# A change to a kernel

A Trainium2 kernel in raw Bass. Each change is traced through the code before it is run; then its result is given, and at the end why.

## The inputs

From the reference program:

~~~python
kernel_name = 'mk_prb_d2_jaxref_r4_b72f57'
~~~

The reference program's inputs, by name, type and shape:

~~~text
L0_attn_x: float32 [4, 512, 512]
L0_attn_Wq: float32 [512, 512]
L0_attn_bq: float32 [512]
L0_attn_Wk: float32 [512, 128]
L0_attn_bk: float32 [128]
L0_attn_Wv: float32 [512, 128]
L0_attn_bv: float32 [128]
L0_attn_Wo: float32 [128, 512]
L0_attn_bo: float32 [512]
L0_ffn_w_gate: float32 [512, 8]
L0_ffn_w1: float32 [8, 512, 1024]
L0_ffn_w3: float32 [8, 512, 1024]
L0_ffn_w2: float32 [8, 1024, 512]
L1_attn_w_qkv: float32 [512, 1536]
L1_attn_w_out: float32 [512, 512]
L1_ffn_w_fc: float32 [1280, 512]
L1_ffn_w_proj: float32 [512, 1280]
~~~

## The kernel

This version passes the check below. Parts that the changes do not touch are left out, as marked.

~~~python
from contextlib import ExitStack
import concourse.bass as bass
from concourse import mybir
F32 = mybir.dt.float32
F32R = mybir.dt.float32r
BF16 = mybir.dt.bfloat16
I32 = mybir.dt.int32
ACT = mybir.ActivationFunctionType
ALU = mybir.AluOpType
AX = mybir.AxisListType.X
P = 128
BATCH, SEQ, D = 4, 512, 512
TOKENS = BATCH * SEQ
KC = D // P
RT = SEQ // P
NT = TOKENS // P
HD = 32
HPG = P // HD
EXPERTS, TOPK, INNER = 8, 2, 1024
SOFTCAP = 30.0
HID = 1280
HM = HID // P
EPS = 1e-5
NEG = -1e30
SLOTS = 256
TILES = (TOPK * TOKENS + EXPERTS * (SLOTS - 1)) // SLOTS
FEWEST = -(-TOPK * TOKENS // SLOTS)
NSLOT = TILES * SLOTS
SC = NSLOT // P
CH = 4
CW = INNER // CH
CSUB = CW // P
UPW = KC * CW
CHW = 2 * UPW + CSUB * D
def chain(eng, sem, start):
    count = [0]
    def link(ins):
        count[0] += 1
        ins.then_inc(sem, 1)
        eng.wait_ge(sem, start + count[0])
    return link
def repeat(eng, n, body):
    body(0, True)
    with eng.Fori(1, n) as i:
        body(i, False)
def turns(eng, turn):
    turn(0, True, False)
    with eng.Fori(1, BATCH - 1) as i:
        turn(i, False, False)
    turn(BATCH - 1, False, True)
def one(ap, i, pattern):
    return ap[bass.ds(i, 1)].rearrange(pattern)
def build(nc, x, wq, bq, wk, bk, wv, bv, wo, bo, w_gate, w1, w3, w2, w_qkv, w_out, w_fc, w_proj, cos, sin, out):
    ctx = ExitStack()
    def dram(name, shape, dt=F32):
        return nc.dram_tensor(name, shape, dt).ap()
# ... lines 57 to 63 left out
    def sb(stack, name, shape, dt=F32, side="left"):
        return stack.enter_context(nc.sbuf_tensor(name, shape, dt, side=side))
    def ps(stack, name, shape, dt=F32):
        return stack.enter_context(nc.psum_tensor(name, shape, dt))
    def sem(name):
        return ctx.enter_context(nc.semaphore(name))
    stage_done = sem("stage_done")
    passed = sem("passed")
    def settle(eng):
        eng.sem_inc(passed, 1)
    def end(eng):
        eng.drain().then_inc(stage_done, 1)
    def begin(eng, k):
        if k:
            eng.wait_ge(stage_done, 5 * k)
# ... lines 79 to 121 left out
    SLABS = 8
    def ternary_signs(eng, low):
        link = chain(eng, sign_step, 0)
        width = HM * D // SLABS
        for m in range(2):
            raw_, sign = (t[:, m].rearrange("p a b -> p (a b)") for t in (tern_raw, tern_sign))
            for n in range(SLABS):
                c = slice(n * width, (n + 1) * width)
                link(eng.tensor_scalar(low[:], raw_[:, c], thr[:, m, 1:2], None, ALU.is_lt))
                link(eng.tensor_scalar(raw_[:, c], raw_[:, c], thr[:, m, 0:1], None, ALU.is_gt))
                link(eng.tensor_tensor(sign[:, c], raw_[:, c], low[:], ALU.subtract))
    def sign_block(k, c):
        m, n = divmod(k, HM)
        if m == 0:
            return tern_sign[:, 0, n, c * P:(c + 1) * P]
        flat = tern_sign[:, 1].rearrange("p a b -> p (a b)")
        return flat[:, c * HID + n * P:c * HID + (n + 1) * P]
    def sign_slice(k):
        m, n = divmod(k, HM)
        if m == 0:
            return fcT[:, :, n * P:(n + 1) * P]
        return projT[:, n, :].rearrange("p (c q) -> p c q", c=KC)
    LN_STEPS = 8
    def norm_buffers(stack, name):
        return dict(stats=sb(stack, name + "_stats", [P, RT, 6]), mv=sb(stack, name + "_mv", [P, RT, 2]),
                    var=sb(stack, name + "_var", [P, RT]), rstd=sb(stack, name + "_rstd", [P, RT]),
                    tmp=sb(stack, name + "_tmp", [P, RT]))
    def statistics(dve, src, ln, t):
        return dve.bn_stats(ln["stats"][:, t, :], src[:, t, :])
# ... lines 151 to 165 left out
    def normed(dve, src, dst, ln):
        for t in range(RT):
            last = dve.tensor_scalar(dst[:, t, :], src[:, t, :], ln["mv"][:, t, 0:1], ln["rstd"][:, t:t + 1],
                                     ALU.subtract, ALU.mult)
        return last
    def rows(ap):
        return ap.rearrange("(k p) n -> p k n", p=P)
    def weights0(W, strips, st):
        G = 4
# ... lines 175 to 184 left out
        def sp(eng):
            eng.dma_start(rq[:], rows(wq)).then_inc(w_in0, 16)
            eng.dma_start(rk[:], rows(wk)).then_inc(w_in0, 16)
            eng.dma_start(rv[:], rows(wv)).then_inc(w_in0, 16)
            eng.dma_start(rwo[:], wo).then_inc(w_in0, 16)
            row = "(o n) -> o n"
# ... lines 191 to 196 left out
        def pool(eng):
# ... lines 198 to 201 left out
            for r, s in ((rq[:].rearrange("p k n -> p (k n)"), qsum[:].rearrange("p k n -> p (k n)")),
                         (braw[:, 0:D], bsum[:])):
                heads = r.rearrange("p (h g d) -> p h g d", g=G, d=HD)
                total = s.rearrange("p (h d) -> p h d", d=HD)
                link(eng.tensor_tensor(total, heads[:, :, 0, :], heads[:, :, 1, :], ALU.add))
                for g in (2, 3):
                    link(eng.tensor_tensor(total, total, heads[:, :, g, :], ALU.add))
            def split_turned(src, name):
                a_hi, a_lo, b_hi, b_lo = (W[f"{name}{v}_{s}"] for v in "AB" for s in ("hi", "lo"))
                def halves(t):
                    flat = t[:].rearrange("p k n -> p (k n)") if len(t.shape) == 3 else t[:]
                    return flat.rearrange("p (h two i) -> p h two i", two=2, i=HD // 2)
                pairs = src.rearrange("p (h i two) -> p h two i", two=2, i=HD // 2)
# ... lines 215 to 220 left out
            def split(src, hi, lo):
                link(eng.tensor_copy(hi, src))
                link(eng.tensor_tensor(lo, src, hi.bitcast(F32), ALU.subtract))
# ... lines 224 to 234 left out
    def norm_stage(weights):
# ... lines 236 to 260 left out
        def x_of(b):
            return xin[:, bass.ds(b, 1)].rearrange("p a t d -> p (a t) d")
        def pool(eng):
            constants(eng)
            eng.iota(token[:], pattern=[[P, NT]], base=0, channel_multiplier=1,
                     allow_small_or_imprecise_dtypes=True)
            attend["pool"](eng)
# ... lines 268 to 273 left out
            def turn(b, first):
                eng.wait_ge(xn_ready, b + 1)
                eng.dma_start(one(xn_b, b, "a p t d -> (a p) t d"), xn[:]).then_inc(xn_stored, 16)
                eng.wait_ge(xtl_done, KC * b + KC)
                for s, t in enumerate((xth, xtl)):
                    eng.dma_start(one(xt0_d[s], b, "a p n -> (a p) n"),
                                  t[:].bitcast(F32).rearrange("p k n -> p (k n)")).then_inc(xt_stored, 16)
# ... lines 281 to 286 left out
        def act(eng):
            def root(b):
                eng.wait_ge(ln_step, LN_STEPS * b + 3)
                nc.scalar.activation(ln["rstd"][:], ln["var"][:], ACT.Sqrt).then_inc(sqrt_done, 1)
            def turn(b, first, last):
# ... lines 292 to 296 left out
                for k in range(KC):
                    eng.wait_ge(xt_done, KC * b + k + 1)
                    nc.scalar.copy(xth[:, k, :], xt_ps[:, k, :]).then_inc(xth_done, 1)
                eng.wait_ge(lgT_done, b + 1)
                if not first:
                    eng.wait_ge(lg_done, b)
                nc.scalar.copy(lgT[:], lgT_ps[0:EXPERTS, :]).then_inc(lgT_copied, 1)
                eng.wait_ge(lg_done, b + 1)
                nc.scalar.copy(logits[:].rearrange("p t e -> p (t e)")[:, bass.ds(b * (RT * EXPERTS), RT * EXPERTS)],
                               lg_ps[:]).then_inc(lg_copied, 1)
            root(0)
# ... lines 308 to 328 left out
            def stats(b):
                for t in range(RT):
                    last = statistics(eng, x_of(b), ln, t)
                layer_norm(eng, ln, ln_step, LN_STEPS * b, sqrt_done, b + 1, last)
# ... lines 333 to 344 left out
        def pe(eng):
            eng.wait_ge(const_done, 10)
            def turn(b, first, last):
# ... lines 348 to 354 left out
                if first:
                    eng.wait_ge(wg_split, 2)
                else:
                    eng.wait_ge(lgT_copied, b)
                for k in range(KC):
# ... lines 360 to 374 left out
    def route_stage():
# ... lines 376 to 405 left out
        def pool(eng):
            eng.iota(e_iota[:], pattern=[[0, NT], [1, EXPERTS]], base=0, channel_multiplier=0,
                     allow_small_or_imprecise_dtypes=True)
            eng.iota(e_below[:], pattern=[[0, NT], [1, EXPERTS]], base=-EXPERTS, channel_multiplier=0,
                     allow_small_or_imprecise_dtypes=True)
            eng.iota(steps[:], pattern=[[0, EXPERTS], [SLOTS, EXPERTS]], base=0, channel_multiplier=0,
                     allow_small_or_imprecise_dtypes=True)
            eng.iota(tile_i[:], pattern=[[1, TILES + 1], [0, EXPERTS]], base=0, channel_multiplier=0,
                     allow_small_or_imprecise_dtypes=True).then_inc(iota_done, 1)
        def act(eng):
            nc.scalar.activation(probs[:], logits[:], ACT.Tanh, scale=1.0 / SOFTCAP).then_inc(tanh_done, 1)
            eng.wait_ge(exp_ready, 1)
            nc.scalar.activation(probs[:], work[:], ACT.Exp, scale=SOFTCAP).then_inc(exp_done0, 1)
            for m in range(2):
                eng.wait_ge(tern_in[m], 16)
                for n in range(HM):
                    nc.scalar.activation(magnitude[:, n % 2], tern_raw[:, m, n], ACT.Abs,
                                         accum_out=sums[:, m, n:n + 1]).then_inc(abs_done, 1)
                    if HM * m + n:
                        eng.wait_ge(abs_done, HM * m + n)
        def pe(eng):
            eng.wait_ge(ahead_done, 1)
            flat = ahead[:].rearrange("p t e -> p (t e)")
            eng.matmul(rank_ps[:], before_b[:], chosen[:].rearrange("p t e -> p (t e)"), start=True, stop=False)
            eng.matmul(rank_ps[:], ones_b[:], flat[:, 0:NT * EXPERTS], start=False, stop=True)
            eng.matmul(count_ps[:], ones_b[:], flat[:, NT * EXPERTS:], start=True, stop=True).then_inc(rank_done, 1)
            eng.wait_ge(tot_done, 1)
            eng.matmul(tot_ps[:], ones[:], tot[:], start=True, stop=True).then_inc(sum_done, 1)
        def dve(eng):
            link = chain(eng, r_step, 0)
            def over_e(ap):
                return ap.unsqueeze(2).to_broadcast(shape)
# ... lines 438 to 489 left out
            eng.tensor_scalar(thr[:, :, 1], mean[:], -0.7, None, ALU.mult).then_inc(thr_done, 1)
        return dict(sp=lambda eng: early["xtl0"](eng), pool=pool, act=act, dve=dve, pe=pe)
    def expert_stage():
        st = ExitStack()
# ... lines 494 to 514 left out
        def last_of(eng):
            return eng.value_load(before_last[0:1, 0:1], min_val=FEWEST - 2, max_val=TILES - 2) + 1
        def between(eng, end_, turn):
            with eng.Fori(1, TILES) as i:
                with eng.If(i < end_):
                    turn(i)
# ... lines 521 to 524 left out
        def load(eng, e, c):
            r = c % 2
            for n, w in enumerate((w1_c, w3_c)):
                eng.dma_start(raw[:, r, n * UPW:(n + 1) * UPW].rearrange("p (k j) -> p k j", k=KC),
                              one(w, e, "a p k i -> (a p) k i")[:, :, c * CW:(c + 1) * CW]).then_inc(w_in[r], 16)
            eng.dma_start(raw[:, r, 2 * UPW:CHW].rearrange("p (s d) -> p s d", s=CSUB),
                          one(w2_c, e, "a c p s d -> (a c) p s d")[c]).then_inc(w_in[r], 16)
        def first_chunks(eng):
            e = eng.value_load(tile_expert[0:1, 0:1], min_val=0, max_val=EXPERTS - 1)
            for c in range(2):
                load(eng, e, c)
        early["experts"] = first_chunks
        def sp(eng):
            last = last_of(eng)
            def turn(i, first):
                e = eng.value_load(tile_expert[0:1, bass.ds(i, 1)], min_val=0, max_val=EXPERTS - 1)
                for c in range(CH):
                    if first and c < 2:
                        continue
                    eng.wait_ge(wlo_done, CH * i + c - 1)
                    load(eng, e, c)
            turn(0, True)
            between(eng, last + 1, lambda i: turn(i, False))
        def pool(eng):
            last = last_of(eng)
            def turn(i, first):
                if not first:
                    eng.wait_ge(xs_t, i)
                eng.tensor_copy(xidx[:], slot_token[:, bass.ds(2 * i, 2)]).then_inc(idx_done, 1)
                eng.wait_ge(idx_done, i + 1)
                settle(eng)
                for h in range(2):
                    eng.indirect_dma_start(out=xg[:, h, :], out_offset=None, in_=xn_d,
                                           in_offset=bass.IndirectOffsetOnAxis(ap=xidx[:, h:h + 1], axis=0)
                                           ).then_inc(x_in, 16)
                eng.wait_ge(x_in, 32 * i + 32)
            turn(0, True)
            between(eng, last + 1, lambda i: turn(i, False))
        def act(eng):
            def split(i, c):
                g, s, r = CH * i + c, c % CH, c % 2
                eng.wait_ge(w_in[r], 48 * (2 * i + c // 2 + 1))
                if not (isinstance(g, int) and g < CH):
                    eng.wait_ge(used, g - CH + 1)
                nc.scalar.copy(whi[:, s, :], raw[:, r, :]).then_inc(whi_done, 1)
            def xs_hi(i):
                eng.wait_ge(xs_t, i + 1)
                nc.scalar.copy(xth[:], x_ps[:]).then_inc(xsh_done, 1)
            def turn(i, first, last=False):
                for c in range(CH):
# ... lines 575 to 585 left out
            def y_rows(i, first):
                eng.wait_ge(used, CH * i + CH)
                nc.scalar.copy(ysb[:], y_ps[:]).then_inc(y_copied, 1)
                eng.wait_ge(y_copied, i + 1)
                eng.dma_start(one(y_t, i, "a p h d -> (a p) h d"), ysb[:]).then_inc(y_stored, 16)
# ... lines 591 to 594 left out
            def middle(i):
                turn(i, False)
                eng.wait_ge(y_stored, 16 * i)
                settle(eng)
# ... lines 599 to 605 left out
        def dve(eng):
            def split(i, c):
                g, s, r = CH * i + c, c % CH, c % 2
                eng.wait_ge(whi_done, g + 1)
                eng.tensor_tensor(wlo[:, s, :], raw[:, r, :], whi[:, s, :].bitcast(F32), ALU.subtract).then_inc(wlo_done, 1)
            def xs_lo(i):
                eng.wait_ge(xsh_done, i + 1)
                eng.tensor_tensor(xtl[:], x_ps[:], xth[:].bitcast(F32), ALU.subtract).then_inc(xsl_done, 1)
# ... lines 614 to 634 left out
            last = last_of(eng)
            between(eng, last, lambda i: turn(i, False))
            turn(last, False, last=True)
        def pe(eng):
            def rows_t(i, first):
                eng.wait_ge(x_in, 32 * i + 32)
                if not first:
                    eng.wait_ge(xsl_done, i)
                for k in range(KC):
                    for h in range(2):
                        last = eng.transpose(x_ps[:, k, h * P:(h + 1) * P], xg[:, h, k * P:(k + 1) * P], ident[:])
                last.then_inc(xs_t, 1)
# ... lines 647 to 693 left out
            last = last_of(eng)
            between(eng, last, lambda i: turn(i, False))
            turn(last, False, last=True)
        return dict(sp=sp, pool=pool, act=act, dve=dve, pe=pe)
    def mlp_stage(W):
# ... lines 699 to 701 left out
        WH = 2 * D
# ... lines 703 to 731 left out
        def x1_of(b):
            return x1[:, bass.ds(b, 1)].rearrange("p a t d -> p (a t) d")
        def w_half(t, b, h):
            return t[:, bass.ds(b, 1), h * WH:(h + 1) * WH].rearrange("p k n -> p (k n)")
        def sp(eng):
            def load_x(b):
                eng.dma_start(x1_of(b), one(r0_b, b, "a p t d -> (a p) t d")).then_inc(r0_in, 16)
            def load_w(b):
                eng.dma_start(raw[:, 0, :], one(qkv_k, b, "a p n -> (a p) n")[:, 0:WH]).then_inc(w_in1[0], 16)
                eng.dma_start(raw[:, 1, 0:D], one(qkv_k, b, "a p n -> (a p) n")[:, WH:]).then_inc(w_in1[1], 16)
                eng.dma_start(raw[:, 1, D:], one(out_k, b, "a p n -> (a p) n")).then_inc(w_in1[1], 16)
            def store_xt(b):
                eng.wait_ge(xtl_done, KC * b + KC)
                for s, t in enumerate((xth, xtl)):
                    eng.dma_start(one(xt1_d[s], b, "a p n -> (a p) n"),
                                  t[:].bitcast(F32).rearrange("p k n -> p (k n)")).then_inc(xt_stored, 16)
            def turn(b, first, last):
                if not last:
# ... lines 750 to 752 left out
                    store_xt(b + 1)
                else:
                    eng.wait_ge(xt_done, KC * BATCH)
                    eng.wait_ge(wlo_done, 2 * BATCH)
# ... lines 757 to 782 left out
            def gathered(b):
                for t in range(RT):
                    eng.wait_ge(yg_in[t], 16 * TOPK * (b + 1))
            def turn(b, first, last):
                if not last:
                    gather(b + 1)
                    gathered(b + 1)
                    settle(eng)
# ... lines 791 to 793 left out
        def act(eng):
            def root(b):
                eng.wait_ge(ln_step, LN_STEPS * b + 3)
                nc.scalar.activation(ln["rstd"][:], ln["var"][:], ACT.Sqrt).then_inc(sqrt_done, 1)
            def xt_hi(b, first=False):
                if not first:
                    eng.wait_ge(xt_stored, 32 * b)
                    eng.wait_ge(hid_done, HM * b)
                for k in range(KC):
                    eng.wait_ge(xt_done, KC * b + k + 1)
                    nc.scalar.copy(xth[:, k, :], xt_ps[k % 2][:]).then_inc(xth_done, 1)
            def turn(b, first, last):
                for m in range(HM):
# ... lines 807 to 814 left out
                    if m < 2:
                        h = m
                        eng.wait_ge(w_in1[h], 16 * (h + 1) * (b + 1))
                        nc.scalar.copy(w_half(W["hi"], b, h), raw[:, h, :]).then_inc(whi_done, 1)
                    if m == 6 and not last:
                        root(b + 1)
# ... lines 821 to 838 left out
            def moments(b, last):
                layer_norm(eng, ln, ln_step, LN_STEPS * b, sqrt_done, b + 1, last)
            def xt_lo(b, first=False):
                if not first:
                    eng.wait_ge(xt_stored, 32 * b)
                    eng.wait_ge(hid_done, HM * b)
                for k in range(KC):
                    eng.wait_ge(xth_done, KC * b + k + 1)
                    eng.tensor_tensor(xtl[:, k, :], xt_ps[k % 2][:], xth[:, k, :].bitcast(F32),
                                      ALU.subtract).then_inc(xtl_done, 1)
# ... lines 849 to 881 left out
        def pe(eng):
            def x_transposed(b, ks, first=False):
                eng.wait_ge(xn_ready, b + 1)
                for k in ks:
                    if not (first and k < 2):
                        eng.wait_ge(xtl_done, KC * b + k - 1)
                    for t in range(RT):
                        last = eng.transpose(xt_ps[k % 2][:, t * P:(t + 1) * P], xn[:, t, k * P:(k + 1) * P], ident[:])
                    last.then_inc(xt_done, 1)
            def turn(b, first, last):
                def hidden(m):
                    q, g = m % 2, HM * b + m
                    if not (first and m < 2):
                        eng.wait_ge(relu_done, g - 1)
                    for k in range(KC):
                        if m == 0:
                            eng.wait_ge(xtl_done, KC * b + k + 1)
                        for v in (xth, xtl):
                            end_ = eng.matmul(h_ps[q][:], fcT[:, k, m * P:(m + 1) * P], v[:, k, :],
                                              start=(k == 0 and v is xth), stop=(k == KC - 1 and v is xtl))
                    end_.then_inc(hid_done, 1)
                hidden(0)
                for m in range(HM):
# ... lines 905 to 907 left out
                    if not last and m >= HM - 2:
                        x_transposed(b + 1, (0, 1) if m == HM - 2 else (2, 3))
                    eng.wait_ge(hlo_done, HM * b + m + 1)
                    if m == 0 and not first:
# ... lines 912 to 920 left out
    WIDTH = [P * (i + 1) for i in range(RT)]
    ORDER = [3, 2, 0, 1]
    BANK_END = [0, 2, 2, 3]
    S_AT = [896, 1024, 512, 0]
    T_WIDTH = [SEQ - P * k for k in range(RT)]
    T_AT = [0, 512, 1024, 896]
    TRI = sum(WIDTH)
    def attention_stage(L, W, V_strip, groups, per_body, per_batch, rotated, xt_d, res_d, dst_d):
        NH = 4 * groups
        HB = 4 * per_body
        bodies = groups // per_body
        batches_per_body = per_body // per_batch if per_body >= per_batch else 1
        VW = P * per_batch
        XB = 1
        n_ = lambda t: f"{t}_{L}"
        st = ExitStack()
        if rotated:
            pth, ptl = (sb(st, n_(t), [P, 2, TRI], F32R) for t in ("pt_hi", "pt_lo"))
        xth = sb(st, n_("axt_hi"), [P, XB, KC, SEQ], F32R)
        xtl = sb(st, n_("axt_lo"), [P, XB, KC, SEQ], F32R)
        if V_strip is None:
            V_strip = strips(st, L)
        stacked = not rotated
        if stacked:
            plain = {w: sb(st, n_(w + "_hi_lo"), [P, 2, SEQ], F32R) for w in "qk"}
            stack = {w: sb(st, n_(w + "_stack"), [3 * HD, 2, HPG, SEQ], F32R) for w in "qk"}
            moved = {w: dram(n_(w + "_moved"), (P, 2, SEQ)) for w in "qk"}
            STACK = dict(q=(0, 0, 1), k=(0, 1, 0))
            moved_out = {w: sem(n_(w + "_moved_out")) for w in "qk"}
            stack_in = {w: sem(n_(w + "_stack_in")) for w in "qk"}
        else:
            qh, ql, kh, kl = (sb(st, n_(t), [P, 2, SEQ], F32R) for t in ("q_hi", "q_lo", "k_hi", "k_lo"))
        vf = sb(st, n_("v"), [P, RT, VW])
        vh, vl = V_strip
        probs = sb(st, n_("p"), [P, 2, TRI])
        if not rotated:
            pth, ptl = (sb(st, n_(t), [P, 2, TRI], F32R) for t in ("pt_hi", "pt_lo"))
        nmax = sb(st, n_("nmax"), [P, 2, RT])
        rsum = sb(st, n_("rsum"), [P, 2, RT, HPG])
        rinv = sb(st, n_("rinv"), [P, RT, HPG])
        oraw = sb(st, n_("o_raw"), [P, SEQ])
        on = sb(st, n_("o_rows"), [P, RT, P])
        oth = sb(st, n_("ot_hi"), [P, per_batch, SEQ], F32R)
        otl = sb(st, n_("ot_lo"), [P, per_batch, SEQ], F32R)
        res = sb(st, n_("res"), [P, 2, D])
        if rotated:
            ra, rb, rot = (sb(st, n_(t), [P, SEQ]) for t in ("ra", "rb", "rot"))
            low = sb(st, "tern_below", [P, HM * D // SLABS], BF16)
            zero = sb(st, "zero", [P, SLOTS])
            table = sb(st, "table", [SC, P])
            zero_done, table_zero, scattered, table_in, tail_zero = (
                sem(n) for n in ("zero_done", "table_zero", "scattered", "table_in", "tail_zero"))
        s_ps = ps(st, n_("s_ps"), [P, 3 * SEQ])
        t_ps = ps(st, n_("t_ps"), [P, 3 * SEQ])
        o_ps = ps(st, n_("o_ps"), [P, SEQ])
        pj = ps(st, n_("pj"), [P, SEQ])
        st.close()
        (s_done, max_done, exp_done, t_done, th_done, tl_done, pv_done, oraw_done, rinv_done, oh_done,
         vh_done, vl_done, pj_done, pj_free, qh_done, ql_done, ro_done) = (sem(n_(t)) for t in (
             "s_done", "max_done", "exp_done", "t_done", "th_done", "tl_done", "pv_done", "oraw_done", "rinv_done",
             "oh_done", "vh_done", "vl_done", "pj_done", "pj_free", "qh_done", "ql_done", "ro_done"))
        strips_zero = sem(n_("strips_zero"))
        xt_in = [sem(n_(f"axt_in{i}")) for i in range(XB)]
        res_in = [sem(n_(f"res_in{i}")) for i in range(2)]
        stored = [sem(n_(f"stored{i}")) for i in range(2)]
        SIGNS_AT = {5: 1, 7: 1, 8: 3, 9: 1, 11: 1, 12: 3, 13: 3, 14: 3, 15: 2, 16: 2}
        def jobs(s):
            out_ = []
            g, left = divmod(s - 6, HPG)
            ended = left == 0 and 0 <= g < groups
            if ended:
                out_ += [("rows", g, 0)]
            for back, parts in ((7, (0, 1)), (8, (2,)), (9, (3,))):
                g, left = divmod(s - back, 4)
                if left == 0 and 0 <= g < groups and (g + 1) % per_batch == 0:
                    out_ += [("out", g, t) for t in parts]
            g, j = s // 4 + 1, s % 4
            if 0 <= g < groups:
                fresh = g % per_batch == 0
                if rotated:
                    out_ += {0: [], 1: [("qA", g, 0), ("qB", g, 0)], 2: [("kA", g, 0), ("kB", g, 0)],
                             3: [("v", g, RT - 1)]}[j]
                else:
                    out_ += {0: [("q", g, 0)], 1: [("k", g, 0)], 2: [("v", g, 0), ("v", g, 1)] if fresh else [],
                             3: [("v", g, 2), ("v", g, 3)] if fresh else []}[j]
            if ended:
                out_ += [("back", (s - 6) // HPG, 0)]
            if rotated:
                before = sum(n for t, n in SIGNS_AT.items() if t < s)
                out_ += [("sign", before + n, 0) for n in range(SIGNS_AT.get(s, 0))]
                if s == NH:
                    out_ += [("table", 0, 0)]
            return out_
        number = {}
        for s in range(-4, NH + 6):
            for job in jobs(s):
                number[job] = len(number)
        uses = sum(len(jobs(s)) for s in range(HB, 2 * HB))
        class At:
            def __init__(self, i=None):
                self.i = i
            def __call__(self, value, per_body_):
                return value if self.i is None else value + per_body_ * (self.i - 1)
            def heads(self, v):
                return self(v, HB)
            def tiles(self, v):
                return self(v, RT * HB)
            def groups(self, v, times=1):
                return self(v, times * per_body)
            def jobs(self, v):
                return self(v, uses)
            def batches(self, v, times=1):
                return self(v, times * batches_per_body)
        def run(eng, step):
            for s in range(-4, HB):
                step(eng, s, At())
            if bodies > 2:
                with eng.Fori(1, bodies - 1) as i:
                    for s in range(HB, 2 * HB):
                        step(eng, s, At(i))
            for s in range(HB * (bodies - 1), NH + 6):
                step(eng, s, At())
        def last_out(g):
            before = ("out", g // per_batch * per_batch - 1, RT - 1)
            return number.get(before)
        def pe_jobs(eng, todo, at):
            for job in todo:
                what, g, t = job
                u = number[job]
                b = g // per_batch
                if u:
                    eng.wait_ge(pj_free, at.jobs(u))
                if what in ("q", "qA") and g % per_batch == 0:
                    eng.wait_ge(xt_in[b % XB], at.batches(32 * (b // XB + 1), 32 // XB))
                x_h, x_l = xth[:, b % XB], xtl[:, b % XB]
                if what == "sign":
                    m, n = divmod(g, HM)
                    eng.wait_ge(sign_step, 3 * SLABS * (m + 1))
                    for c in range(KC):
                        last = eng.transpose(pj[:].bitcast(BF16)[:, c * P:(c + 1) * P], sign_block(g, c), ident_b[:])
                    last.then_inc(pj_done, 1)
                    continue
                if what == "table":
                    eng.wait_ge(table_in, 16)
                    eng.transpose(pj[:, 0:SC], table[:], ident[0:SC, 0:SC]).then_inc(pj_done, 1)
                    continue
                if what in ("rows", "back"):
                    if what == "rows":
                        eng.wait_ge(oraw_done, at.groups(g + 1))
                    else:
                        eng.wait_ge(pj_free, at.jobs(number[("rows", g, 0)] + 1))
                    for i in range(RT):
                        src = oraw[:, i * P:(i + 1) * P] if what == "rows" else on[:, i, :]
                        last = eng.transpose(pj[:, i * P:(i + 1) * P], src, ident[:])
                    last.then_inc(pj_done, 1)
                    continue
                if what == "out":
                    eng.wait_ge(pj_free, at.jobs(number[("back", g, 0)] + 1))
                    c = slice(t * P, (t + 1) * P)
                    terms = [(a[:, k, c], w_[:, k, :]) for k in range(per_batch)
                             for a, w_ in ((oth, W["o_hi"]), (oth, W["o_lo"]), (otl, W["o_hi"]))]
                    if rotated:
                        terms += [(W["ones_r"][:, 0:P], W["bo_hi"][:]), (W["ones_r"][:, 0:P], W["bo_lo"][:])]
                    o = pj[:]
                elif what == "v" and rotated:
                    for i in range(RT):
                        c = slice(i * P, (i + 1) * P)
                        terms = [(a[:, k, c], w_[:, k, :]) for k in range(KC)
                                 for a, w_ in ((x_h, W["v_hi"]), (x_h, W["v_lo"]), (x_l, W["v_hi"]))]
                        terms += [(W["ones_r"][:, 0:P], W["bv_hi"][:]), (W["ones_r"][:, 0:P], W["bv_lo"][:])]
                        for n, (a, b_) in enumerate(terms):
                            last = eng.matmul(pj[:, c], a, b_, start=(n == 0), stop=(n == len(terms) - 1))
                    last.then_inc(pj_done, 1)
                    continue
                elif what == "v":
                    c = slice(t * P, (t + 1) * P)
                    terms = [(a[:, k, c], w_[:, k, :]) for k in range(KC)
                             for a, w_ in ((x_h, W["v_hi"]), (x_h, W["v_lo"]), (x_l, W["v_hi"]))]
                    o = pj[:]
                else:
                    w_hi, w_lo = W[what + "_hi"], W[what + "_lo"]
                    c = slice((g % per_batch) * P, (g % per_batch + 1) * P)
                    terms = [(w_[:, k, c], v[:, k, :]) for k in range(KC)
                             for w_, v in ((w_hi, x_h), (w_hi, x_l), (w_lo, x_h))]
                    if rotated:
                        terms += [(W["b" + what + "_hi"][:], W["ones_r"][:]), (W["b" + what + "_lo"][:], W["ones_r"][:])]
                    o = pj[:]
                for n, (a, b_) in enumerate(terms):
                    last = eng.matmul(o, a, b_, start=(n == 0), stop=(n == len(terms) - 1))
                last.then_inc(pj_done, 1)
        def pe_step(eng, s, at):
            if 0 <= s < NH:
                g, j = divmod(s, 4)
                if j == 0:
                    if rotated:
                        eng.wait_ge(ql_done, at.groups(2 * g + 2, 2))
                    else:
                        for w in "qk":
                            eng.wait_ge(stack_in[w], at.groups(48 * (g + 1), 48))
                if s:
                    eng.wait_ge(exp_done, at.tiles(RT * s))
                r = slice(HD * j, HD * (j + 1))
                for i in ORDER:
                    o = s_ps[:, S_AT[i]:S_AT[i] + WIDTH[i]]
                    if stacked:
                        pairs = [(stack["q"][:, g % 2, j], stack["k"][:, g % 2, j])]
                    else:
                        pairs = [(a[r, g % 2], b[r, g % 2]) for a, b in ((qh, kh), (qh, kl), (ql, kh))]
                    for n, (a, b) in enumerate(pairs):
                        eng.matmul(o, a[:, i * P:(i + 1) * P], b[:, 0:WIDTH[i]], start=(n == 0), stop=False)
                    eng.matmul(s_ps[:, S_AT[i] + i * P:S_AT[i] + (i + 1) * P], ident_b[:], mask_b[:],
                               start=False, stop=True).then_inc(s_done, 1)
            pe_jobs(eng, jobs(s)[:1], at)
            m = s - 1
            if 0 <= m < NH:
                eng.wait_ge(exp_done, at.tiles(RT * (m + 1)))
                if m:
                    eng.wait_ge(tl_done, at.heads(m))
                for k in range(RT):
                    for i in range(k, RT):
                        last = eng.transpose(t_ps[:, T_AT[k] + (i - k) * P:T_AT[k] + (i - k + 1) * P],
                                             probs[:, m % 2, S_AT[i] + k * P:S_AT[i] + (k + 1) * P], ident[:])
                last.then_inc(t_done, 1)
            pe_jobs(eng, jobs(s)[1:2], at)
            m = s - 2
            if 0 <= m < NH:
                g, j = divmod(m, 4)
                eng.wait_ge(tl_done, at.heads(m + 1))
                if j == 0 and g:
                    eng.wait_ge(oraw_done, at.groups(g))
                if j % 2 == 0:
                    eng.wait_ge(vl_done, at.groups(2 * g + j // 2 + 1, 2))
                for k in range(RT):
                    o = o_ps[:, k * P:SEQ]
                    c = slice(T_AT[k], T_AT[k] + T_WIDTH[k])
                    for n, (a, b) in enumerate(((vh, pth), (vh, ptl), (vl, pth))):
                        last = eng.matmul(o, a[:, k, j * P:(j + 1) * P], b[:, m % 2, c],
                                          start=(j == 0 and k == 0 and n == 0), stop=(j == 3 and k == 3 and n == 2))
                last.then_inc(pv_done, 1)
            pe_jobs(eng, jobs(s)[2:], at)
        def strip(t, half):
            return t[:, :, 320 * half:320 * (half + 1)].rearrange("p k (j c) -> p k j c", j=2)[:, :, :, 0:HD]
        def v_of(g, half):
            c = (g % per_batch) * P + 2 * HD * half
            return vf[:, :, c:c + 2 * HD].rearrange("p k (j d) -> p k j d", j=2)
        def strips_due(s):
            if s % 2 == 0 and 0 <= s < NH:
                return s // 4, s % 4 // 2
        def scale_of(what):
            return HD ** -0.5 if what[0] == "q" else 1.0
        def act_jobs(eng, todo, at):
            for job in todo:
                what, g, t = job
                if what == "sign":
                    eng.wait_ge(pj_done, at.jobs(number[job] + 1))
                    nc.scalar.copy(sign_slice(g), pj[:].bitcast(BF16)[:, 0:D].rearrange("p (c q) -> p c q", c=KC)
                                   ).then_inc(pj_free, 1)
                    continue
                if what == "back":
                    eng.wait_ge(pj_done, at.jobs(number[job] + 1))
                    if last_out(g) is not None:
                        eng.wait_ge(pj_done, at.jobs(last_out(g) + 1))
                    nc.scalar.copy(oth[:, g % per_batch, :], pj[:]).then_inc(oh_done, 1)
                    continue
                if what[0] not in "qk" or what.endswith("A"):
                    continue
                if stacked:
                    dst = plain[what][:, 0]
                    if g:
                        eng.wait_ge(moved_out[what], at.groups(16 * g, 16))
                else:
                    dst = (qh if what[0] == "q" else kh)[:, g % 2, :]
                if what.endswith("B"):
                    eng.wait_ge(ro_done, at.groups(2 * g + (what[0] == "k") + 1, 2))
                else:
                    eng.wait_ge(pj_done, at.jobs(number[job] + 1))
                if g >= 2 and not stacked:
                    eng.wait_ge(s_done, at.tiles(RT * 4 * (g - 1)))
                nc.scalar.activation(dst, rot[:] if rotated else pj[:], ACT.Copy,
                                     scale=scale_of(what)).then_inc(qh_done, 1)
        def act_step(eng, s, at):
            if 0 <= s < NH:
                q = s % 2
                g, j = divmod(s, HPG)
                if s >= 2:
                    eng.wait_ge(t_done, at.heads(s - 1))
                if g >= 2 and j == 0:
                    eng.wait_ge(rinv_done, at.groups(g - 1))
                for n, i in enumerate(ORDER):
                    eng.wait_ge(max_done, at.tiles(RT * s + BANK_END[n] + 1))
                    c = slice(S_AT[i], S_AT[i] + WIDTH[i])
                    nc.scalar.activation(probs[:, q, c], s_ps[:, c], ACT.Exp, bias=nmax[:, q, i:i + 1],
                                         accum_out=rsum[:, g % 2, i, j:j + 1]).then_inc(exp_done, 1)
            act_jobs(eng, jobs(s)[:1], at)
            m = s - 1
            if 0 <= m < NH:
                eng.wait_ge(t_done, at.heads(m + 1))
                if m >= 2:
                    eng.wait_ge(pv_done, at.heads(m - 1))
                nc.scalar.copy(pth[:, m % 2, :], t_ps[:, 0:TRI]).then_inc(th_done, 1)
            if s % HPG == 1 and 0 <= s - 5 < NH:
                g = (s - 5) // HPG
                eng.wait_ge(pv_done, at.heads(HPG * (g + 1)))
                if g:
                    eng.wait_ge(pj_done, at.jobs(number[("rows", g - 1, 0)] + 1))
                nc.scalar.copy(oraw[:], o_ps[:]).then_inc(oraw_done, 1)
            if strips_due(s):
                g, half = strips_due(s)
                if half == 0:
                    b = g // per_batch
                    eng.wait_ge(pj_free, at.jobs(number[("v", b * per_batch, RT - 1)] + 1))
                if g:
                    eng.wait_ge(pv_done, at.heads(4 * g - 2 + 2 * half))
                elif half == 0 and not rotated:
                    eng.wait_ge(strips_zero, 2)
                nc.scalar.copy(strip(vh, half), v_of(g, half)).then_inc(vh_done, 1)
            act_jobs(eng, jobs(s)[1:], at)
        def dve_jobs(eng, todo, at):
            for job in todo:
                what, g, t = job
                u = number[job]
                b = g // per_batch
                if what == "sign":
                    continue
                if what == "table":
                    eng.wait_ge(pj_done, at.jobs(u + 1))
                    eng.tensor_copy(slot_token[:], pj[:, 0:SC]).then_inc(pj_free, 1)
                elif what == "rows":
                    eng.wait_ge(exp_done, at.tiles(RT * HPG * (g + 1)))
                    if g:
                        eng.wait_ge(pj_free, at.jobs(number[("rows", g - 1, 0)] + 1))
                        eng.wait_ge(pj_done, at.jobs(number[("back", g - 1, 0)] + 1))
                    eng.reciprocal(rinv[:], rsum[:, g % 2]).then_inc(rinv_done, 1)
                    eng.wait_ge(rinv_done, at.groups(g + 1))
                    eng.wait_ge(pj_done, at.jobs(u + 1))
                    eng.tensor_tensor(on[:].rearrange("p i (j d) -> p i j d", d=HD),
                                      pj[:].rearrange("p (i j d) -> p i j d", d=HD, j=HPG),
                                      rinv[:].unsqueeze(3).to_broadcast([P, RT, HPG, HD]), ALU.mult).then_inc(pj_free, 1)
                elif what == "back":
                    eng.wait_ge(oh_done, at.groups(g + 1))
                    eng.tensor_tensor(otl[:, g % per_batch, :], pj[:], oth[:, g % per_batch, :].bitcast(F32),
                                      ALU.subtract).then_inc(pj_free, 1)
                elif what == "v":
                    if g and (t == 0 or rotated):
                        eng.wait_ge(vl_done, at.groups(2 * g, 2))
                    eng.wait_ge(pj_done, at.jobs(u + 1))
                    eng.tensor_copy(vf[:].rearrange("p t n -> p (t n)") if rotated else vf[:, t, :], pj[:]).then_inc(pj_free, 1)
                elif what == "out":
                    eng.wait_ge(pj_done, at.jobs(u + 1))
                    eng.wait_ge(res_in[t % 2], at.batches(16 * (2 * b + t // 2 + 1), 32))
                    eng.tensor_tensor(res[:, t % 2, :], pj[:], res[:, t % 2, :], ALU.add).then_inc(pj_free, 1)
                elif what.endswith("A"):
                    eng.wait_ge(pj_done, at.jobs(u + 1))
                    eng.tensor_tensor(ra[:], pj[:], W["cos"][:], ALU.mult).then_inc(pj_free, 1)
                else:
                    turn = 2 * g + (what[0] == "k") + 1
                    src = pj
                    if rotated:
                        eng.wait_ge(pj_done, at.jobs(u + 1))
                        eng.tensor_tensor(rb[:], pj[:], W["sin"][:], ALU.mult).then_inc(pj_free, 1)
                        eng.wait_ge(pj_free, at.jobs(u + 1))
                        eng.tensor_tensor(rot[:], ra[:], rb[:], ALU.add).then_inc(ro_done, 1)
                        src = rot
                        eng.wait_ge(ro_done, at.groups(turn, 2))
                    if stacked:
                        hi, lo = plain[what][:, 0], plain[what][:, 1]
                    else:
                        hi, lo = (t[:, g % 2, :] for t in ((qh, ql) if what[0] == "q" else (kh, kl)))
                    eng.wait_ge(qh_done, at.groups(turn, 2))
                    ins = eng.scalar_tensor_tensor(lo, src[:], scale_of(what), hi.bitcast(F32),
                                                   ALU.mult, ALU.subtract)
                    ins.then_inc(ql_done if rotated else pj_free, 1)
        def dve_step(eng, s, at):
            if 0 <= s < NH:
                q = s % 2
                for n, i in enumerate(ORDER):
                    eng.wait_ge(s_done, at.tiles(RT * s + BANK_END[n] + 1))
                    eng.tensor_reduce(nmax[:, q, i:i + 1], s_ps[:, S_AT[i]:S_AT[i] + WIDTH[i]], AX, ALU.max,
                                      negate=True).then_inc(max_done, 1)
            dve_jobs(eng, jobs(s)[:1], at)
            m = s - 1
            if 0 <= m < NH:
                eng.wait_ge(th_done, at.heads(m + 1))
                if m >= 2:
                    eng.wait_ge(pv_done, at.heads(m - 1))
                eng.tensor_tensor(ptl[:, m % 2, :], t_ps[:, 0:TRI], pth[:, m % 2, :].bitcast(F32),
                                  ALU.subtract).then_inc(tl_done, 1)
            if strips_due(s):
                g, half = strips_due(s)
                eng.wait_ge(vh_done, at.groups(2 * g + half + 1, 2))
                eng.tensor_tensor(strip(vl, half), v_of(g, half), strip(vh, half).bitcast(F32),
                                  ALU.subtract).then_inc(vl_done, 1)
            dve_jobs(eng, jobs(s)[1:], at)
        res_t = res_d.rearrange("(t p) d -> t p d", p=P)
        dst_t = dst_d.rearrange("(t p) d -> t p d", p=P)
        def load_xt(eng, b, at):
            for t, src in ((xth, xt_d[0]), (xtl, xt_d[1])):
                eng.dma_start(t[:, b % XB].bitcast(F32).rearrange("p k n -> p (k n)"),
                              one(src, at.batches(b), "a p n -> (a p) n")).then_inc(xt_in[b % XB], 16)
        early["xt" + L] = lambda eng: load_xt(eng, 0, At())
        def load_res(eng, b, t, at):
            eng.dma_start(res[:, t % 2, :], one(res_t, at.batches(RT * b + t, RT), "a p d -> (a p) d")
                          ).then_inc(res_in[t % 2], 16)
        batches = groups // per_batch
        def sp_step(eng, s, at):
            if rotated and s == NH:
                eng.wait_ge(pj_done, number[("v", groups - 1, RT - 1)] + 1)
                early["experts"](eng)
            for job in jobs(s):
                what, g, t = job
                b = g // per_batch
                if what == "out":
                    eng.wait_ge(pj_free, at.jobs(number[job] + 1))
                    eng.dma_start(one(dst_t, at.batches(RT * b + t, RT), "a p d -> (a p) d"),
                                  res[:, t % 2, :]).then_inc(stored[t % 2], 16)
                    nb, nt_ = (b, t + 2) if t < 2 else (b + 1, t - 2)
                    if nb < batches:
                        eng.wait_ge(stored[t % 2], at.batches(16 * (2 * b + t // 2 + 1), 32))
                        load_res(eng, nb, nt_, at)
                if stacked and what in ("q", "k"):
                    eng.wait_ge(pj_free, at.jobs(number[job] + 1))
                    settle(eng)
                    if g:
                        eng.wait_ge(stack_in[what], at.groups(48 * g, 48))
                        settle(eng)
                    eng.dma_start(moved[what], plain[what][:].bitcast(F32)).then_inc(moved_out[what], 16)
                    if g >= 2:
                        eng.wait_ge(s_done, at.tiles(RT * HPG * (g - 1)))
                        settle(eng)
                    eng.wait_ge(moved_out[what], at.groups(16 * (g + 1), 16))
                    settle(eng)
                    for n, s_ in enumerate(STACK[what]):
                        eng.dma_start(stack[what][n * HD:(n + 1) * HD, g % 2].bitcast(F32),
                                      moved[what][:, s_, :].rearrange("(j d) n -> d j n", d=HD)
                                      ).then_inc(stack_in[what], 16)
                end_of = ("v", g, RT - 1) if per_batch == 1 else ("k", (b + 1) * per_batch - 1, 0)
                if job == end_of and b + XB < batches:
                    eng.wait_ge(pj_done, at.jobs(number[job] + 1))
                    load_xt(eng, b + XB, at)
        def sp(eng):
            for t in range(2):
                load_res(eng, 0, t, At())
            if rotated:
                times = (TILES - FEWEST) * SLOTS * D // (P * SLOTS)
                eng.wait_ge(zero_done, 1)
                eng.dma_start(y_d[FEWEST * SLOTS:].rearrange("r (h c) -> (r h) c", c=SLOTS).rearrange("(p n) c -> p n c", p=P),
                              zero[:].unsqueeze(1).to_broadcast([P, times, SLOTS])).then_inc(tail_zero, 16)
            run(eng, sp_step)
            if rotated:
                eng.wait_ge(tail_zero, 16)
            for q in range(2):
                eng.wait_ge(stored[q], 16 * 2 * batches)
        def pool(eng):
            if not rotated:
                for t in V_strip:
                    eng.memset(t[:].bitcast(F32), 0.0).then_inc(strips_zero, 1)
                return
            eng.memset(zero[:], 0.0).then_inc(zero_done, 1)
            eng.wait_ge(zero_done, 1)
            eng.dma_start(slot_tok_d.rearrange("(c p) o -> c (p o)", p=P), zero[0:SC, 0:P]).then_inc(table_zero, 16)
            eng.wait_ge(table_zero, 16)
            for k in range(TOPK):
                for t in range(NT):
                    eng.indirect_dma_start(out=slot_tok_d, out_offset=bass.IndirectOffsetOnAxis(
                        ap=slot[:, k, t:t + 1], axis=0), in_=token[:, t:t + 1], in_offset=None).then_inc(scattered, 16)
            ternary_signs(eng, low)
            eng.wait_ge(scattered, 16 * TOPK * NT)
            eng.dma_start(table[:], slot_tok_d.rearrange("(c p) o -> c (p o)", p=P)).then_inc(table_in, 16)
            eng.wait_ge(table_in, 16)
        return dict(sp=sp, pool=pool, act=lambda e: run(e, act_step),
                    dve=lambda e: run(e, dve_step), pe=lambda e: run(e, pe_step))
    def strips(stack, L):
        return [sb(stack, f"v_strip_{s}_{L}", [P, RT, 640], F32R) for s in ("hi", "lo")]
    def with_zero_strips(stage, pair, done):
        def pool(eng):
            for t in pair:
                last = eng.memset(t[:].bitcast(F32), 0.0)
            last.then_inc(done, 1)
            eng.wait_ge(done, 1)
        return dict(stage, pool=pool)
    for s in ("hi", "lo"):
        W0[f"o_{s}"] = sb(layer0, f"w0_o_{s}", [P, 1, D], F32R)
        W0[f"bo_{s}"] = sb(layer0, f"b0_o_{s}", [1, D], F32R)
    W0["ones_r"] = sb(layer0, "ones_r", [1, SEQ], F32R)
    W0["cos"] = sb(layer0, "cos_sb", [P, SEQ])
    W0["sin"] = sb(layer0, "sin_sb", [P, SEQ])
    strip0 = strips(layer0, "l0")
    x_rows = x.rearrange("b t d -> (b t) d")
    out_rows = out.rearrange("b t d -> (b t) d")
    stages = [norm_stage(lambda stack: weights0(W0, strip0, stack)), route_stage(),
              attention_stage("l0", W0, strip0, BATCH, 2, 1, True, xt0_d, x_rows, r0_d)]
    layer0.close()
    stages.append(expert_stage())
    layer1 = ExitStack()
    W1 = {s: sb(layer1, f"w1_{s}", [P, KC, 4 * D], F32R) for s in ("hi", "lo")}
    for n, name in enumerate(("q", "k", "v", "o")):
        for s in ("hi", "lo"):
            W1[f"{name}_{s}"] = W1[s][:, :, n * D:(n + 1) * D]
    stages.append(mlp_stage(W1))
    ternary.close()
    stages.append(attention_stage("l1", W1, None, BATCH * 4, 4, 4, False, xt1_d, r1_d, out_rows))
    layer1.close()
    block = ctx.enter_context(nc.Block())
    def program(eng, name):
        for k, stage in enumerate(stages):
            begin(eng, k)
            stage[name](eng)
            if k + 1 < len(stages):
                end(eng)
    @block.sync
    def _(sp):
        program(sp, "sp")
    @block.gpsimd
    def _(pool):
        program(pool, "pool")
    @block.scalar
    def _(act):
        program(act, "act")
    @block.vector
    def _(dve):
        program(dve, "dve")
    @block.tensor
    def _(pe):
        program(pe, "pe")
    ctx.close()
NAMES = ["L0_attn_x", "L0_attn_Wq", "L0_attn_bq", "L0_attn_Wk", "L0_attn_bk", "L0_attn_Wv", "L0_attn_bv", "L0_attn_Wo",
         "L0_attn_bo", "L0_ffn_w_gate", "L0_ffn_w1", "L0_ffn_w3", "L0_ffn_w2", "L1_attn_w_qkv", "L1_attn_w_out",
         "L1_ffn_w_fc", "L1_ffn_w_proj"]
def kernel(**inputs):
# ... lines 1450 to 1454 left out
    angle = (np.arange(SEQ, dtype=np.float32)[None, :] * np.tile(inv_freq, P // (HD // 2))[:, None]).astype(np.float32)
    nc = bacc.Bacc("TRN2", target_bir_lowering=False, num_devices=1)
    arrays, args = {}, []
    for name in NAMES:
        a = np.ascontiguousarray(inputs[name])
        arrays[f"in_{name}"] = a
        args.append(nc.dram_tensor(f"in_{name}", a.shape, mybir.dt.from_np(a.dtype), kind="ExternalInput").ap())
    for name, a in (("cos", np.cos(angle)), ("sin", np.sin(angle))):
        arrays[f"in_{name}"] = a
        args.append(nc.dram_tensor(f"in_{name}", a.shape, F32, kind="ExternalInput").ap())
    args.append(nc.dram_tensor("out_0", (BATCH, SEQ, D), F32, kind="ExternalOutput").ap())
# ... lines 1466 to 1469 left out
~~~

## The check

Each version is built for the chip and then run in the instruction-level simulator with its race detector on. The run must end, and the outputs must be finite and agree with the reference within bounds. A version can fail by a data race, a semaphore race, a deadlock, NaN or inf, wrong values, a read of memory that it has not written, or a refusal by the build. The simulator fills memory that was never written with NaN and refuses most reads of bytes that still belong to an earlier tile.

## Change 1, to the kernel above

~~~diff
--- before.py
+++ after.py
@@ -1130,7 +1130,10 @@
                         eng.matmul(o, a[:, i * P:(i + 1) * P], b[:, 0:WIDTH[i]], start=(n == 0), stop=False)
                     eng.matmul(s_ps[:, S_AT[i] + i * P:S_AT[i] + (i + 1) * P], ident_b[:], mask_b[:],
                                start=False, stop=True).then_inc(s_done, 1)
-            pe_jobs(eng, jobs(s)[:1], at)
+            todo = jobs(s)
+            slots = {0: (), 1: (1,), 2: (1, 3), 3: (0, 1, 3)}.get(len(todo), (0, 1, 2) + (3,) * len(todo))
+            put = lambda place: pe_jobs(eng, [job for job, slot_ in zip(todo, slots) if slot_ == place], at)
+            put(0)
             m = s - 1
             if 0 <= m < NH:
                 eng.wait_ge(exp_done, at.tiles(RT * (m + 1)))
@@ -1141,7 +1144,7 @@
                         last = eng.transpose(t_ps[:, T_AT[k] + (i - k) * P:T_AT[k] + (i - k + 1) * P],
                                              probs[:, m % 2, S_AT[i] + k * P:S_AT[i] + (k + 1) * P], ident[:])
                 last.then_inc(t_done, 1)
-            pe_jobs(eng, jobs(s)[1:2], at)
+            put(1)
             m = s - 2
             if 0 <= m < NH:
                 g, j = divmod(m, 4)
@@ -1156,8 +1159,12 @@
                     for n, (a, b) in enumerate(((vh, pth), (vh, ptl), (vl, pth))):
                         last = eng.matmul(o, a[:, k, j * P:(j + 1) * P], b[:, m % 2, c],
                                           start=(j == 0 and k == 0 and n == 0), stop=(j == 3 and k == 3 and n == 2))
+                    if k == 0:
+                        put(2)
                 last.then_inc(pv_done, 1)
-            pe_jobs(eng, jobs(s)[2:], at)
+            else:
+                put(2)
+            put(3)
         def strip(t, half):
             return t[:, :, 320 * half:320 * (half + 1)].rearrange("p k (j c) -> p k j c", j=2)[:, :, :, 0:HD]
         def v_of(g, half):
@@ -1218,12 +1225,6 @@
                 if m >= 2:
                     eng.wait_ge(pv_done, at.heads(m - 1))
                 nc.scalar.copy(pth[:, m % 2, :], t_ps[:, 0:TRI]).then_inc(th_done, 1)
-            if s % HPG == 1 and 0 <= s - 5 < NH:
-                g = (s - 5) // HPG
-                eng.wait_ge(pv_done, at.heads(HPG * (g + 1)))
-                if g:
-                    eng.wait_ge(pj_done, at.jobs(number[("rows", g - 1, 0)] + 1))
-                nc.scalar.copy(oraw[:], o_ps[:]).then_inc(oraw_done, 1)
             if strips_due(s):
                 g, half = strips_due(s)
                 if half == 0:
@@ -1235,6 +1236,12 @@
                     eng.wait_ge(strips_zero, 2)
                 nc.scalar.copy(strip(vh, half), v_of(g, half)).then_inc(vh_done, 1)
             act_jobs(eng, jobs(s)[1:], at)
+            if s % HPG == 1 and 0 <= s - 5 < NH:
+                g = (s - 5) // HPG
+                eng.wait_ge(pv_done, at.heads(HPG * (g + 1)))
+                if g:
+                    eng.wait_ge(pj_done, at.jobs(number[("rows", g - 1, 0)] + 1))
+                nc.scalar.copy(oraw[:], o_ps[:]).then_inc(oraw_done, 1)
         def dve_jobs(eng, todo, at):
             for job in todo:
                 what, g, t = job
~~~

### Trace

1. The hunks in order.
   - PE, first: `pe_jobs(eng, jobs(s)[:1], at)` becomes a table `slots` and a helper `put(place)`. It touches PSUM `pj` and semaphores `pj_done`, `pj_free`.
   - PE, second: `jobs(s)[1:2]` before PV becomes `put(1)`.
   - PE, third: `put(2)` is called after k == 0 inside the PV loop on `o_ps`, or in an `else` when there is no PV. `put(3)` stands where `jobs(s)[2:]` was.
   - ACT, fourth and fifth: the `oraw` copy from `o_ps`, with its `pv_done` and `pj_done` waits, moves from before the strips to after `act_jobs(eng, jobs(s)[1:], at)`.

2. Is every job issued once and in number order? The lengths give () ; (1) ; (1,3) ; (0,1,3) ; (0,1,2,3,3,...). Each tuple is nondecreasing, `zip` cuts the long one, and its length 3+n covers n jobs. `else:` is aligned with `if 0 <= m < NH:`, so place 2 runs exactly once: at s = -4..1 and s ≥ NH+2 by the else, otherwise at k == 0. So `eng.wait_ge(pj_free, at.jobs(u))` still meets jobs as `number` counts them.

3. Are names disturbed? `pe_jobs` has its own `last`, `c`, `g`, `o`. After `put(2)`, k = 1 reassigns `o`, `c` and `last`, so `last.then_inc(pv_done, 1)` is attached to the k = 3 matmul. The lambda runs within the same step, so its `todo`, `slots` and `at` are current. In the l1 Fori, s runs 16..31 and job lists are fixed in Python, so the trip offset `uses` is unchanged.

4. Can a job between k = 0 and k = 1 spoil the accumulation in `o_ps`? Bytes per partition: `s_ps` 6144 (3 banks), `t_ps` 6144 (3), `o_ps` 2048 (1), `pj` 2048 (1), which is 8 banks. The Trainium skill's PSUM page says a `first_mm` matmul clears bits only in the bank of its output. Jobs write only `pj`; the PV start flag is given once, at `j == 0 and k == 0 and n == 0`. The partial sums survive.

5. Does place 2 deadlock? PE at step s has S(s), place 0, T(s-1), place 1, PV(s-2) k = 0, place 2, rest of PV. Take l0, s = 13: out (g = 1, t = 3) and three signs, places 0,1,2,3. The second sign waits for the first's `pj_free`, given by ACT in `jobs(s)[1:]`. Had the `oraw` copy stayed ahead, ACT would wait for `pv_done` ≥ 12, which is PV(11), the one paused in the middle: a cycle. The fifth hunk puts that copy after the jobs, so ACT frees sign one, PE issues sign two, finishes PV(11) and raises `pv_done`; sign three follows at place 3, ACT frees it, then copies `oraw`. No cycle remains here.

6. What else stands before `jobs(s)[1:]` on ACT? Exp(s) waits `t_done` s-1 from PE step s-1. Th(s-1) waits `t_done` s, from T(s-1), already ahead of place 1, and `pv_done` s-2, whose last head is s-3, finished in PE step s-1. Strips at even s wait `pv_done` of `4 * g - 2 + 2 * half`, which equals s-2. None needs the PV in progress.

7. And on DVE? At l0 s = 9 the list is out, qA, qB, sign. qB at place 2 waits for DVE to free qA, which comes after tl(8). Tl(8) needs th(8) from ACT, hence T(8), issued earlier in the same PE step; its `pv_done` bound is 7, PE step 8. Out at place 0 needs only `res_in`, loaded by SP from earlier stores. In l1 at s = 14 the list is rows, v0, v1, back. v1 at place 2 waits for v0's free; DVE v0 waits `vl_done` 8, made by its own strips of step 14, whose ACT partner needs `pv_done` 12, heads up to 11, PE step 13. It closes.

8. First jobs now move behind T(s-1) when there are one or two. In l1, for example, rows and back at s = 10 take places 1 and 3. DVE handles rows before tl(9). T(9) waits for `exp_done` of step 9 and `tl_done` 9, which DVE and ACT supply in step 9. PV(8) needs `tl_done` 9 as well, not tl(9). Likewise one q job at s = 4: ACT's first job waits for place 1 before th(3), while T(3) needs `exp_done` 16 and `tl_done` 3 only. Nothing on PE before place 1 asks for ACT's th(s-1).

9. Rows needs `oraw_done` g+1. ACT makes that at step 4g+5 and rows is at 4g+6, so the later placing within 4g+5 is still earlier than the reader's step. ACT's jobs in 4g+5 wait at most for PE place 3 of 4g+5, which waits for frees from DVE or ACT jobs, none from `oraw`. For g = 3 in l0: the copy at s = 17, rows at s = 18, where PV is absent and rows, back take 1 and 3.

10. Does the moved copy race? It still waits `pv_done` 4(g+1), and for g > 0 the previous rows' `pj_done`, before overwriting `oraw`. The next group's first PV waits `eng.wait_ge(oraw_done, at.groups(g))`, so no write to the `o_ps` bank meets the read. ACT jobs that lost the earlier `pv_done` wait at s%4 == 1 are qB, k and signs: they write `qh` under `s_done`, `plain` under `moved_out`, and the sign slices, none read by PV. The strips and `pth` carry their own `pv_done` waits.

11. Is `pj` still exclusive, and `pj_free` unambiguous? Each PE job waits for all u earlier frees before writing, and each free follows that job's `pj_done`. For q, k and back, DVE frees only after ACT's `qh_done`, `ro_done` or `oh_done` handoff. Increments from ACT and DVE are thus serialised by PE. SP's reload of `xth` waits for the `pj_done` of a job whose number is unchanged.

12. The tail in l0, s = 16: out, sign, sign, table at places 0..3. The middle sign sits in PV(14) and ACT frees its predecessor after strips are no longer due. Table at place 3 waits `table_in` from Pool, which needs only scatter and sign work. The left-out parts of other stages are untouched.

13. Weighing: the riskiest new access is the place-2 job that pauses PV while waiting for `pj_free`. It is closed by moving the `oraw` copy behind ACT's remaining jobs, and by every other wait on ACT and DVE before them reaching back to PE step s-1 or to T(s-1). No fault was found; the forecast is that it passes.

Verdict before the run: it passes the check (chance of passing: 94 in 100).

### Result

The version passed the check.

## Why change 1 passed

A near version deadlocked:

~~~text
DeadlockException: Deadlock detected!
simulate(): machine quiescent with 9 timeline(s) still parked — deadlock:
  Core 0: PE waits for ACT, ACT waits for PE.
  The program has branches, so an instruction said to be still to come may never run.
  Core 0: PE is stuck at I-6914 (EventSemaphore, just before kernel.py:1060): pj_free_l0 (Sem159) is 42 and must be >= 43. ACT I-1713 (TensorCopy, kernel.py:1183) would add 1, but comes 2 instructions after I-1710, where ACT is stuck; 22 more instructions would add to it.
[cut]
~~~

From that version to this one:

~~~diff
--- before.py
+++ after.py
@@ -1226,10 +1226,4 @@
                     eng.wait_ge(pv_done, at.heads(m - 1))
                 nc.scalar.copy(pth[:, m % 2, :], t_ps[:, 0:TRI]).then_inc(th_done, 1)
-            if s % HPG == 1 and 0 <= s - 5 < NH:
-                g = (s - 5) // HPG
-                eng.wait_ge(pv_done, at.heads(HPG * (g + 1)))
-                if g:
-                    eng.wait_ge(pj_done, at.jobs(number[("rows", g - 1, 0)] + 1))
-                nc.scalar.copy(oraw[:], o_ps[:]).then_inc(oraw_done, 1)
             if strips_due(s):
                 g, half = strips_due(s)
@@ -1243,4 +1237,10 @@
                 nc.scalar.copy(strip(vh, half), v_of(g, half)).then_inc(vh_done, 1)
             act_jobs(eng, jobs(s)[1:], at)
+            if s % HPG == 1 and 0 <= s - 5 < NH:
+                g = (s - 5) // HPG
+                eng.wait_ge(pv_done, at.heads(HPG * (g + 1)))
+                if g:
+                    eng.wait_ge(pj_done, at.jobs(number[("rows", g - 1, 0)] + 1))
+                nc.scalar.copy(oraw[:], o_ps[:]).then_inc(oraw_done, 1)
         def dve_jobs(eng, todo, at):
             for job in todo:
~~~

The easiest place to break it was place 2, where PE stops between `k == 0` and the rest of PV. There `pe_jobs` waits on `pj_free` before PV's `last.then_inc(pv_done, 1)`.

Recounting `number` for l0 gives the step. At s = 13 the jobs are out and three signs, numbers 41 to 44, so place 2 holds sign 43. It needs `pj_free` of 43, which means that ACT has freed sign 42. PV(11), which is paused there, supplies the twelfth `pv_done`.

The near version ran the `oraw` copy before `act_jobs(eng, jobs(s)[1:], at)`. There `eng.wait_ge(pv_done, at.heads(HPG * (g + 1)))` asks for 12 (g = 2), so ACT waited for PV(11) and PE waited for ACT. The message agrees: PE is stuck with `pj_free_l0` at 42, needing 43, and a later ACT TensorCopy would add the 1. It does not name the wait at I-1710; that this is the `pv_done` wait is likely.

This version puts `act_jobs(eng, jobs(s)[1:], at)` ahead of that wait. ACT frees sign 42, PE finishes PV(11), and the copy follows.

The deciding rule comes from the code: ACT and PE each run their waits in program order, and a wait must not precede the increment on which its own producer depends.

On a chip. No chip run of this version is shown, and a pass in the simulator leaves that open.

The trace in hindsight. The forecast was right. Step 5 decided it and predicted the near version's cycle at s = 13, sign 43.

False in detail:
- Step 7, "needs only `res_in`": DVE's out job also waits `pj_done`.
- Step 11, "only after ACT's `qh_done`, `ro_done` or `oh_done` handoff": in l0, qA, qB, kA and kB are freed after `pj_done` alone, and `ro_done` is raised by DVE.
- Step 12, "needs only scatter and sign work": Pool also waits `zero_done` and `table_zero`.
- Step 13, "reaching back to PE step s-1 or to T(s-1)": `max_done` rests on S(s) in the same step, still ahead of place 2.

None alters the finding. The pass settles the deadlock and race doubts in the simulator.

To carry over. When a job with a wait is moved inside an accumulation loop ahead of its completion increment, check that the engine freeing that job does not first wait for that same increment.
